# A change to a kernel

A Trainium2 kernel in raw Bass. Each change is traced through the code before it is run; then its result is given, and at the end why.

## The inputs

From the reference program:

~~~python
kernel_name = 'mk_gnn_resnorm_d1_gnn_r16_466f2a'
~~~

The reference program's inputs, by name, type and shape:

~~~text
x: float32 [3125, 128]
src: int32 [100000]
dst: int32 [100000]
edge_type_5: int32 [100000]
L0_gnn_W_Q: float32 [5, 8, 128, 16]
L0_gnn_W_K: float32 [5, 8, 128, 16]
L0_gnn_W_V: float32 [5, 8, 128, 16]
L0_gnn_attn_bias: float32 [5, 8]
L0_gnn_out_proj_w: float32 [128, 128]
L0_gnn_out_proj_b: float32 [128]
L0_gnn_ln_gamma: float32 [128]
L0_gnn_ln_beta: float32 [128]
~~~

## The kernel

This version passes the check below. Parts that the changes do not touch are left out, as marked.

~~~python
import concourse.bass as bass
from concourse import mybir
from contextlib import ExitStack
N = 3125
E = 100000
R = 5
H = 8
D = 16
C = 128
NB = 25
NQ = 196
HQ = 98
NT = 4 * NQ
KEYS = N * R
DUP_ROW = KEYS + 128
ROWS = 16128
QW = C + H
AW = C + H
NEG = -1.0e9
FAR = -1.0e30
EPS = 1e-5
SPAN = 24
SLOTS = 64
LC = H + 1
LAG = 23
KR = 27
OR = 25
PF = 3
SEEK = 250
POOL = 10304
TURNS = (3, 6, 9, 13, 16)
EARLY = (17, 18, 19, 20)
NORMS = (5, 6, 7, 13, 14)
FETCH = 2
F32 = mybir.dt.float32
BF16 = mybir.dt.bfloat16
I32 = mybir.dt.int32
U32 = mybir.dt.uint32
ALU = mybir.AluOpType
ACT = mybir.ActivationFunctionType
AX = mybir.AxisListType
def first_quad(b):
    return max(8 * b - 2, 0)
def last_quad(b):
    return min(8 * b + 9, NQ - 1)
def last_block(q):
    return min((16 * q + 58) // 128, NB - 1)
class Own:
    def __init__(self, sems, inc, per):
        self.sems = sems
        self.inc = inc
        self.per = per
    def wait(self, eng, turn):
        n = len(self.sems)
        if n == 1:
            eng.wait_ge(self.sems[0], (turn + 1) * (self.inc * self.per))
        else:
            eng.wait_ge(self.sems[turn % n], (turn // n + 1) * self.inc * self.per)
    def wait_all(self, eng, times):
        for t in range(max(times - len(self.sems), 0), times):
            self.wait(eng, t)
    def end(self, ins, i):
        sem = self.sems[0] if len(self.sems) == 1 else self.sems[i % len(self.sems)]
        for one in ins if isinstance(ins, list) else [ins]:
            one.then_inc(sem, self.inc)
class Counted:
    def __init__(self, sem, per):
        self.sem = sem
        self.per = per
        self.values = []
    def wait(self, eng, turn):
        eng.wait_ge(self.sem, self.values[turn])
    def wait_all(self, eng, times):
        self.wait(eng, times - 1)
    def end(self, ins, i):
        for one in ins if isinstance(ins, list) else [ins]:
            one.then_inc(self.sem, 1)
class Queues:
    def __init__(self, nc, ctx, parent=None):
        self.nc = nc
        self.ctx = ctx
        self.parent = parent
        self.steps = dict(parent.steps) if parent else {}
        names = ("scalar", "vector", "gpsimd", "tensor")
        self.tick = parent.tick if parent else ctx.enter_context(nc.semaphore("tick"))
        self.counts = parent.counts if parent else {k: ctx.enter_context(nc.semaphore("n_" + k)) for k in names}
        self.count = {}
        self.lists = {"sync": [], "scalar": [], "vector": [], "gpsimd": [], "tensor": []}
    def step(self, eng, name, inc, rolled):
        if name in self.steps:
            return
        inc, n, per = (*inc, 1)[:3] if isinstance(inc, tuple) else (inc, 1, 1)
        if inc == 1 and not rolled:
            self.steps[name] = Counted(self.counts[eng], per)
        else:
            self.steps[name] = Own([self.ctx.enter_context(self.nc.semaphore(f"s_{name}_{k}")) for k in range(n)],
                                   inc, per)
    def loop(self, count, body, rolled):
        for eng, name, inc, _, _ in body:
            self.step(eng, name, inc, rolled)
        for key in self.lists:
            mine = [b for b in body if b[0] == key]
            if not mine:
                continue
            if rolled:
                self.lists[key].append((None, mine, count))
            else:
                for i in range(count):
                    for _, name, inc, after, emit in mine:
                        fixed = [a if len(a) == 3 else (a[0], i + a[1]) for a in after]
                        self.lists[key].append((i, name, fixed, lambda e, i=i, emit=emit: emit(e, i)))
    def once(self, eng, name, inc, after, emit):
        self.step(eng, name, inc, False)
        self.lists[eng].append((-1, name, after, lambda e: emit(e, 0)))
    def at(self, eng, name, inc, turn, after, emit):
        self.step(eng, name, inc, False)
        self.lists[eng].append((turn, name, after, emit))
    def number(self):
        self.count = dict(self.parent.count) if self.parent else dict.fromkeys(self.lists, 0)
        for key, entries in self.lists.items():
            for turn, name, *_ in entries:
                if turn is not None and isinstance(self.steps[name], Counted):
                    one = self.steps[name]
                    self.count[key] += one.per
                    assert turn in (-1, len(one.values)), (name, turn, len(one.values))
                    one.values.append(self.count[key])
    def turn(self, eng, mine, i, key):
        for _, name, _, after, emit in mine:
            for a in after:
                if len(a) == 3:
                    self.steps[a[0]].wait_all(eng, a[2])
                elif a[1] == 0 or not isinstance(i, int) or i + a[1] >= 0:
                    self.steps[a[0]].wait(eng, i + a[1])
            if key == "gpsimd":
                eng.sem_inc(self.tick, 1)
            self.steps[name].end(emit(eng, i), i)
    def emit(self, key, eng):
        for entry in self.lists[key]:
            if entry[0] is None:
                _, mine, count = entry
                self.turn(eng, mine, 0, key)
                with eng.Fori(1, count) as i:
                    self.turn(eng, mine, i, key)
                continue
            turn, name, after, emit = entry
            for a in after:
                if len(a) == 3:
                    self.steps[a[0]].wait_all(eng, a[2])
                elif a[1] >= 0:
                    self.steps[a[0]].wait(eng, a[1])
            self.steps[name].end(emit(eng), max(turn, 0))
class Region:
    def __init__(self, ap):
        self.ap = ap
        self.off = 0
    def take(self, shape, dt=F32, parts=128):
        n = 1
        for k in shape:
            n *= k
        words = n if dt not in (BF16,) else (n + 1) // 2
        a = self.ap[0:parts, self.off:self.off + words]
        self.off += words
        if dt != F32:
            a = a.bitcast(dt)
        names = "abcde"[:len(shape)]
        if len(shape) > 1:
            a = a.rearrange(f"p ({' '.join(names)}) -> p {' '.join(names)}",
                            **{m: k for m, k in zip(names, shape)})
        return a
def build(nc, x, src, dst, typ, wqs, wk, wv, bias, wo, bo, gamma, beta, out):
    ctx = ExitStack()
    with ctx:
        def sb(name, shape, dt=F32):
            return ctx.enter_context(nc.sbuf_tensor(name, shape, dt))
        def ps(name, shape, dt=F32):
            return ctx.enter_context(nc.psum_tensor(name, shape, dt))
        KV = nc.dram_tensor("KVtab", [NB * 640, 2 * C], F32).ap()
        QT = nc.dram_tensor("Qtab", [NB * 640, QW], F32).ap()
        QF = nc.dram_tensor("Qfast", [NB * 640, 3 * C], BF16).ap()
        MX = nc.dram_tensor("MXtab", [ROWS, H], F32).ap()
        ACC = nc.dram_tensor("ACCtab", [ROWS, AW], F32).ap()
        CT = nc.dram_tensor("Ctab", [NB * 640, 48], BF16).ap()
        LB = [nc.dram_tensor(f"Ltab{b}", [(last_quad(b) - first_quad(b) + 1) * 512, LC], F32).ap() for b in range(NB)]
# ... lines 184 to 187 left out
        aggT = sb("aggT", [128, NB * 128 + 32])
        hb = sb("hb", [128, 10, C])
        keyf = sb("keyf", [128, NT])
        kvi = sb("kvi", [128, NT], U32)
        relk = sb("relk", [128, NT], BF16)
        reln = sb("reln", [128, NT], BF16)
        woT = sb("woT", [128, C])
        bb = sb("bb", [128, R, H])
        bob = sb("bob", [128, C])
        gab = sb("gab", [128, C])
# ... lines 198 to 204 left out
        strel = sb("strel", [128, NB], U32)
        n0i = sb("n0i", [1, NQ], I32)
        kbi = sb("kbi", [1, NQ], I32)
        flag = sb("flag", [1, 1], I32)
        pp = [ps(f"pp{i}", [128, 512]) for i in range(8)]
        early = Region(pool[:, :])
        xT = early.take([NB * 128])
        W = early.take([2, R, C])
# ... lines 213 to 234 left out
        stf = temp.take([NB])
        n0f = temp.take([NQ])
        t4 = temp.take([NQ, 4])
        viol = temp.take([4], F32, HQ)
        v196 = temp.take([NQ])
        lim6 = temp.take([NQ])
        v25 = temp.take([2, NB])
        tot = temp.take([8])
# ... lines 243 to 252 left out
        once("gpsimd", "pid", 1, [], lambda e, i: e.iota(
            pid[:, :], [[0, 1]], base=0, channel_multiplier=1, allow_small_or_imprecise_dtypes=True))
        once("gpsimd", "nf", 1, [], lambda e, i: e.iota(
            nf[:, :], [[128, NB]], base=0, channel_multiplier=1, allow_small_or_imprecise_dtypes=True))
# ... lines 257 to 337 left out
        def turn(name, plane, need, before):
            for c in range(2):
                for j in range(4):
                    once("tensor", name, 1, [(need, None, 1), ("id", None, 1)] + before,
                         lambda e, i, c=c, j=j: e.transpose(
                             pp[6 + c][:, j * HQ:(j + 1) * HQ], plane[:, c, j:512:4], ident[0:HQ, 0:HQ]))
        def turned(c):
            return pp[6 + c][:, 0:4 * HQ].rearrange("p (j r) -> p r j", j=4)
        def place(t, c):
            return t[:, c * 4 * HQ:(c + 1) * 4 * HQ].rearrange("p (r j) -> p r j", j=4)
        def first_nodes():
            for c in range(2):
                once("tensor", "tn0", 1, [("fd", None, 1), ("id", None, 1)], lambda e, i, c=c: e.matmul(
                    pp[7][:, c * HQ:(c + 1) * HQ], fd[:, c, 0:1].broadcast_to([HQ, 128]), ident[0:HQ, 0:HQ],
                    start=True, stop=True))
# ... lines 353 to 380 left out
        def violations():
            once("tensor", "vt", 1, [("v1", None, 1), ("v2", None, 1), ("v3r", None, 1), ("ones", None, 1),
                                     ("keyf", None, 2)],
                 lambda e, i: e.matmul(pp[7][0:1, 256:260], ones[0:HQ, :], viol[:, :], start=True, stop=True))
# ... lines 385 to 412 left out
        def lift(e, b, out_, w, r0, r1):
            return e.matmul(out_, xT[:, b * 128:(b + 1) * 128],
                            w[:, r0:r1, :].rearrange("p r c -> p (r c)"), start=True, stop=True)
        def parts(ap):
            return ap.rearrange("p (r c) -> p r c", c=C)
        at = q.at
        def turn_x(b, before):
            P = pp[4 + b % 2][:, 256:384]
            at("tensor", "xt", 1, b, [("xl", None, 2), ("id", None, 1), ("pk2", b - 4), ("xtc", b - 2)],
               lambda e: e.transpose(P, xs[:, b, :], ident[:, :]))
            return lambda: at("scalar", "xtc", 1, b, [("xt", b)] + before, lambda e: e.activation(
                xT[:, b * 128:(b + 1) * 128], P, ACT.Copy))
        def early_q(b, part):
            P = pp[6]
# ... lines 427 to 527 left out
        def _(e):
            run("sync", e)
        @block.scalar
        def _(e):
            run("scalar", e)
        @block.vector
        def _(e):
            run("vector", e)
        @block.gpsimd
        def _(e):
            run("gpsimd", e)
        @block.tensor
        def _(e):
            run("tensor", e)
def general(q, pp, v):
    once, loop = q.once, q.loop
    KV, QT, MX, ACC = v["KV"], v["QT"], v["MX"], v["ACC"]
    keyf, kvi, ident, pid, aggT = (v[k] for k in ("keyf", "kvi", "ident", "pid", "aggT"))
    room = Region(v["ring"][:, :])
    def sb(name, shape, dt=F32):
        return room.take(shape[1:], dt)
# ... lines 549 to 566 left out
    L = sb("g_L", [128, NT * H])
# ... lines 568 to 575 left out
    X = sb("g_X", [128, H, 128])
    mx = sb("g_mx", [128, H])
    ex = sb("g_ex", [128, H])
    EV = sb("g_EV", [128, AW])
    up = sb("g_up", [128, AW])
    KR, LB0, LB1, TT = pp[0][:, 0:128], pp[1], pp[2], pp[3][:, 0:AW]
    at = bass.ds
    def gather(buf, tab, idx):
        return lambda e, i: e.indirect_dma_start(buf[:, :], None, tab, bass.IndirectOffsetOnAxis(idx[:, 0:1], 0))
    def scatter(buf, tab, idx):
        return lambda e, i: e.indirect_dma_start(tab, bass.IndirectOffsetOnAxis(idx[:, 0:1], 0), buf[:, :], None)
    def row_of(col):
        return lambda e, i: e.matmul(KR, col[:, 0:1].broadcast_to([128, 128]), ident[:, :], start=True, stop=True)
    def spread(e, i):
        for h in range(H):
            last = e.matmul((LB0, LB1)[h // 4][:, (h % 4) * 128:(h % 4 + 1) * 128],
                            lg[:, h:h + 1].broadcast_to([128, 128]), ident[:, :], start=True, stop=True)
        return last
# ... lines 594 to 650 left out
    loop(NT, [
# ... lines 652 to 675 left out
        ("gpsimd", "gsa", 16, [("bup", 0), ("bwi", 0), ("bga", 0)], scatter(up, ACC, wi)),
    ], True)
    ca = sb("c_a", [128, R, AW])
    cs = sb("c_s", [128, R, H])
    cg = sb("c_g", [128, C])
    loop(NB, [
# ... lines 682 to 684 left out
        ("vector", "ceps", 1, [("cld", 0), ("cmul", -1)], lambda e, b: e.tensor_scalar(
            cs[:, :, :], ca[:, :, C:AW], 1e-12, None, ALU.add)),
        ("vector", "crec", 1, [("ceps", 0)], lambda e, b: e.reciprocal(cs[:, :, :], cs[:, :, :])),
    ] + [
        ("vector", f"cm{r}", 1, [("crec", 0)], lambda e, b, r=r: e.tensor_tensor(
            ca[:, r, 0:C].rearrange("p (h d) -> p h d", d=D), ca[:, r, 0:C].rearrange("p (h d) -> p h d", d=D),
            cs[:, r, :, None].broadcast_to([128, H, D]), ALU.mult)) for r in range(R)
    ] + [
        ("vector", "cmul", 1, [(f"cm{r}", 0) for r in range(R)] + [("ctr", -1)], lambda e, b: e.tensor_reduce(
# ... lines 694 to 699 left out
def finish(q, pp, v):
# ... lines 701 to 703 left out
    res = room.take([NB, C])
    hb = room.take([2, C])
    st = room.take([2, 6])
    mv = room.take([2, 2])
    sd = room.take([2])
    epst = room.take([1])
    q.once("vector", "feps", 1, [], lambda e, i: e.memset(epst[:, :], EPS))
    def stats(p, src, before):
        return [
            ("vector", f"{p}bs", 1, before, lambda e, b: e.bn_stats(st[:, b % 2, :], src(b))),
            ("vector", f"{p}ba", 1, [(f"{p}bs", 0)], lambda e, b: e.bn_aggr(mv[:, b % 2, :], st[:, b % 2, :])),
            ("scalar", f"{p}sq", 1, [(f"{p}ba", 0), ("feps", None, 1)], lambda e, b: e.activation(
                sd[:, b % 2:b % 2 + 1], mv[:, b % 2, 1:2], ACT.Sqrt, bias=epst[:, 0:1])),
            ("vector", f"{p}rc", 1, [(f"{p}sq", 0)], lambda e, b: e.reciprocal(
                sd[:, b % 2:b % 2 + 1], sd[:, b % 2:b % 2 + 1])),
            ("vector", f"{p}nm", 1, [(f"{p}rc", 0)], lambda e, b: e.tensor_scalar(
                src(b), src(b), mv[:, b % 2, 0:1], sd[:, b % 2:b % 2 + 1], ALU.subtract, ALU.mult)),
        ]
    h = lambda b: hb[:, b % 2, :]
    body = [
        ("tensor", "fo", 1, [("agg", None, NB), ("fh0", -1)], lambda e, b: e.matmul(
            pp[6][:, 0:128], aggT[:, b * 128:(b + 1) * 128], woT[:, :], start=True, stop=True)),
        ("vector", "fh0", 1, [("fo", 0), ("fcp", -1)], lambda e, b: e.tensor_tensor(h(b), pp[6][:, 0:128], bob[:, :], ALU.add)),
        ("vector", "fh1", 1, [("fh0", 0)], lambda e, b: e.tensor_tensor(h(b), h(b), xs[:, b, :], ALU.add)),
    ] + stats("f", h, [("fh1", 0)]) + [
        ("vector", "fg", 1, [("fnm", 0)], lambda e, b: e.tensor_tensor(h(b), h(b), gab[:, :], ALU.mult)),
        ("vector", "fb", 1, [("fg", 0)], lambda e, b: e.tensor_tensor(h(b), h(b), beb[:, :], ALU.add)),
        ("vector", "fx", 1, [("fb", 0)], lambda e, b: e.tensor_tensor(h(b), h(b), xs[:, b, :], ALU.add)),
# ... lines 732 to 738 left out
def fast(q, pp, v):
    q.ends = []
    at = q.at
    ring, xs, aggT, hb, keyf, kvi, relk, reln = (
        v[k] for k in ("ring", "xs", "aggT", "hb", "keyf", "kvi", "relk", "reln"))
    woT, bb, bob, gab, beb, identb, nk, io32, strel, n0i, kbi = (
        v[k] for k in ("woT", "bb", "bob", "gab", "beb", "identb", "nk", "io32", "strel", "n0i", "kbi"))
    wq, ident = v["wq"], v["ident"]
    negb = v["negb"]
# ... lines 748 to 752 left out
    X = room.take([2, H, SLOTS])
# ... lines 754 to 762 left out
    LR = sb("LR", [128, KR, 4, LC])
    lwin = sb("lwin", [128, SLOTS * LC])
    pen = sb("pen", [128, 2, SLOTS])
    mxs = sb("mxs", [128, R, H])
    m2 = sb("m2", [128, R, H])
    sm = sb("sm", [128, R, H])
    c16 = sb("c16", [128, R, 16])
    cres = sb("cres", [128, R, 16])
    cst = sb("cst", [128, R, 3, 16], BF16)
# ... lines 772 to 774 left out
    one = sb("one", [128, 1])
    epst = sb("epst", [128, 1])
    st = sb("st", [128, 2, 6])
    mv = sb("mv", [128, 2, 10, 2])
    sd = sb("sd", [128, 2, 10])
    at("vector", "npid", 1, 0, [("pid", None, 1)], lambda e: e.tensor_scalar(
        npid[:, :], pid[:, :], -1.0, None, ALU.mult))
    at("vector", "one", 1, 0, [], lambda e: e.memset(one[:, :], 1.0))
    at("vector", "eps", 1, 0, [], lambda e: e.memset(epst[:, :], EPS))
    at("vector", "az", 1, 0, [], lambda e: e.memset(aggT[:, :], 0.0))
    regs = {}
    def values(e, key, table, what, k):
        if k % 8 == 0 or (key, what) not in regs:
            base = k - k % 8
            n = min(8, NQ - base)
            if (key, what) not in regs:
                regs[key, what] = [e.alloc_register(f"{what}{m}") for m in range(8)]
            e.load(regs[key, what][:n], table[0:1, base:base + n])
        top = (N - 1) * (5 if table is kbi else 1)
        return e.snap(regs[key, what][k % 8], min_val=0, max_val=top)
    def gathers(k):
        def emit(e):
            return [e.indirect_dma_start(
                kv[:, k % KR, j, :], None, KV, bass.IndirectOffsetOnAxis(kvi[:, 4 * k + j:4 * k + j + 1], 0))
                for j in range(4)]
        at("gpsimd", "kv", (16, 6, 4), k, [("tabk", None, NB), ("woT", None, 1), ("av", k - KR), ("prod", k - KR), ("kv", k - 6)]
           , emit)
    def spread(k):
        def emit(e):
            for j in range(4):
                last = e.matmul(pp[0][:, j * C:(j + 1) * C],
                                relk[:, 4 * k + j:4 * k + j + 1].broadcast_to([128, 128]), identb[:, :],
                                start=True, stop=True)
            return last
        at("tensor", "bc", 1, k, [("relk", None, 1), ("idb", None, 1), ("pk0", None, NB), ("abs", k - 1)], emit)
        at("scalar", "abs", 1, k, [("bc", k), ("npid", 0), ("oh", k - 1), ("tabk", None, NB)],
           lambda e: e.activation(ab[:, :], pp[0][:, :], ACT.Abs, bias=npid[:, 0:1]))
        at("scalar", "oh", 1, k, [("abs", k), ("one", 0), ("ce", k - OR)],
           lambda e: e.activation(ohr[:, k % OR, :], ab[:, :], ACT.Relu, bias=one[:, 0:1], scale=-1.0))
    def load_q(k):
        at("sync", "qw", (16, 3), k, [("tp", None, 2), ("tq", max(last_block(k) - 2, -1)), ("kbi", None, 1), ("qe", k - 2)],
           lambda e: e.dma_start(qwin[:, k % 2, :], QF[bass.ds(values(e, "sync", kbi, "kq", k), 128), :]))
    def make_q(b, turn):
        n = b - 2
        if turn == 0:
            at("tensor", "xq", 1, n, [("pk1", None, NB), ("ql1", n - 1)],
               lambda e: e.transpose(pp[1][:, 0:C], xs[:, b, :], ident[:, :]))
            at("scalar", "xqc", 1, n, [("xq", n), ("qa1", n - 1), ("tabk", None, NB)],
               lambda e: e.activation(xqT[:, :], pp[1][:, 0:C], ACT.Copy, scale=0.25))
            return
        half, part = divmod(turn - 1, 3)
        r0, r1 = (0, 4) if half == 0 else (4, R)
        P = pp[1][:, 0:(r1 - r0) * C]
        sums, cut = (("qa", "qh"), ("qs", "qm"), ("qt", "ql"))[part]
        def emit(e):
            last = e.matmul(P, xqT[:, :], wq[:, r0:r1, :].rearrange("p r c -> p (r c)"), start=True, stop=part == 0)
            for m in range(part):
                last = e.matmul(P.rearrange("p (r c) -> p r c", c=C), negb[:, :], stq[:, r0:r1, m, :],
                                start=False, stop=m == part - 1)
            return last
        before = ("xqc", n) if turn == 1 else (("qh0", "qm0", "ql0", "qh1", "qm1")[turn - 2], n)
        at("tensor", f"{sums}{half}", 1, n, [before, ("wlq", None, 1), ("idn", None, 1)], emit)
        at("scalar", f"{cut}{half}", 1, n, [(f"{sums}{half}", n), ("tq", n - 1)], lambda e: e.activation(
            stq[:, r0:r1, part, :], P.rearrange("p (r c) -> p r c", c=C), ACT.Copy))
        if turn == 6:
            at("sync", "tq", (16, 2), n, [("ql1", n)], lambda e: e.dma_start(
                QF[b * 640:(b + 1) * 640, :].rearrange("(p r) c -> p (r c)", r=R),
                stq[:, :, :, :].rearrange("p r m c -> p (r m c)")))
    def queries(k):
        def emit(e):
            for j in range(4):
                for m in range(3):
                    last = e.matmul(pp[2 + k % 2][:, j * C:(j + 1) * C], ohr[:, k % OR, j * C:(j + 1) * C],
                                    qwin[:, k % 2, m * C:(m + 1) * C], start=(m == 0), stop=(m == 2))
            return last
        at("tensor", "qe", 1, k, [("oh", k), ("qw", k), ("prod", k - 2)], emit)
    def holders(k):
        return [b for b in range(NB) if first_quad(b) <= k <= last_quad(b)]
    written = {}
    def logits(k, part):
        used = [(f"lb{b}", None, last_quad(b) - first_quad(b) + 1) for b in holders(k - KR)] if k >= KR else []
        if part == 0:
            at("vector", "prod", 1, k, [("qe", k), ("kv", k), ("red", k - 1)], lambda e: e.tensor_tensor(
                prod[:, :].rearrange("p (j c) -> p j c", j=4), pp[2 + k % 2][:, :].rearrange("p (j c) -> p j c", j=4),
                kv[:, k % KR, :, 0:C], ALU.mult))
        elif part == 1:
            at("vector", "red", 1, k, [("prod", k), ("ta", k - KR)] + used, lambda e: e.tensor_reduce(
                LR[:, k % KR, :, 0:H], prod[:, :].rearrange("p (j h d) -> p j h d", j=4, d=D), AX.X, ALU.add))
        elif part == 2:
            at("vector", "kc", 1, k, [("keyf", None, 2)] + used, lambda e: e.tensor_copy(
                LR[:, k % KR, :, H], keyf[:, 4 * k:4 * k + 4]))
        else:
            for b in holders(k):
                t = written.get(b, 0)
                written[b] = t + 1
                f = (k - first_quad(b)) * 512
                at("sync", f"lb{b}", 16, t, [("red", k), ("kc", k)], lambda e, b=b, f=f: e.dma_start(
                    LB[b][f:f + 512, :].rearrange("(p j) c -> p (j c)", j=4),
                    LR[:, k % KR, :, :].rearrange("p j c -> p (j c)")))
    def fetch(b):
        n = last_quad(b) - first_quad(b) + 1
        at("gpsimd", "sg", (16, 2), b, [(f"lb{b}", None, n), ("xa", R * b - 1)],
           lambda e: e.indirect_dma_start(lwin[:, :], None, LB[b], bass.IndirectOffsetOnAxis(strel[:, b:b + 1], 0)))
    def maxima(t, part):
        b, r = divmod(t, R)
        win = lwin.rearrange("p (j c) -> p c j", c=LC)
        if part == 0:
            at("vector", "pen", 1, t, [("sg", b), ("xa", t - 2), ("nk", None, 1)], lambda e: e.tensor_scalar(
                pen[:, t % 2, :], win[:, H, :], nk[:, r, b:b + 1], FAR, ALU.not_equal, ALU.mult))
        elif part == 1:
            at("vector", "xa", 1, t, [("pen", t), ("ex", t - 2)], lambda e: e.tensor_tensor(
                X[:, t % 2, :, :], win[:, 0:H, :], pen[:, t % 2, None, :].broadcast_to([128, H, SLOTS]), ALU.add))
        elif part == 2:
            at("vector", "xm", 1, t, [("xa", t), ("ms", t - R)], lambda e: e.tensor_reduce(
                mxs[:, r, :], X[:, t % 2, :, :], AX.X, ALU.max))
        elif part == 3:
            at("vector", "ms", 1, t, [("xm", t), ("mt", t - R)], lambda e: e.tensor_tensor(
                m2[:, r, :], mxs[:, r, :], bb[:, r, :], ALU.add))
        elif part == 4:
            at("vector", "mt", 1, t, [("ms", t), ("ex", t - R), ("cl1", b - 1)],
               lambda e: e.scalar_tensor_tensor(
                   c16[:, r, 0:H], m2[:, r, :], NEG, bb[:, r, :], ALU.max, ALU.subtract))
        else:
            at("vector", "mu", 1, t, [("mt", t)], lambda e: e.tensor_scalar(
                c16[:, r, 0:H], c16[:, r, 0:H], -1.0, None, ALU.mult))
    def exps(t):
        b, r = divmod(t, R)
        def emit(e):
            return [e.activation(X[:, t % 2, h, :], X[:, t % 2, h, :], ACT.Exp, bias=c16[:, r, h:h + 1],
                                 accum_out=sm[:, r, h:h + 1]) for h in range(H)]
        at("scalar", "ex", (1, 1, H), t, [("mu", t), ("ra", b - 1)], emit)
    def constants(b):
        at("vector", "ra", 1, b, [("ex", R * b + R - 1)], lambda e: e.tensor_scalar(
            c16[:, :, H:16], sm[:, :, :], 1e-12, None, ALU.add))
        at("vector", "rb", 1, b, [("ra", b)], lambda e: e.reciprocal(c16[:, :, H:16], c16[:, :, H:16]))
        cs = cst[:, :, :, :]
        at("vector", "ch", 1, b, [("rb", b), ("cw", b - 1)], lambda e: e.tensor_copy(cs[:, :, 0, :], c16[:, :, :]))
        at("vector", "cl0", 1, b, [("ch", b)], lambda e: e.tensor_tensor(
            cres[:, :, :], c16[:, :, :], cs[:, :, 0, :], ALU.subtract))
        at("vector", "cm", 1, b, [("cl0", b)], lambda e: e.tensor_copy(cs[:, :, 1, :], cres[:, :, :]))
        at("vector", "cl1", 1, b, [("cm", b)], lambda e: e.tensor_tensor(
            cs[:, :, 2, :], cres[:, :, :], cs[:, :, 1, :], ALU.subtract))
        at("sync", "cw", (16, 2), b, [("cl1", b)], lambda e: e.dma_start(
            CT[b * 640:(b + 1) * 640, :].rearrange("(p r) c -> p (r c)", r=R),
            cs.rearrange("p r m c -> p (r m c)")))
    def load_c(k):
        n = last_block(k) + 1
        at("sync", "cl", (16, 3), k, [("cw", None, n), ("kbi", None, 1), ("ce", k - 3)],
           lambda e: e.dma_start(cwin[:, k % 3, :], CT[bass.ds(values(e, "sync", kbi, "kc", k), 128), :]))
    def bring(k):
        def emit(e):
            for j in range(4):
                for m in range(3):
                    last = e.matmul(pp[4 + k % 2][:, j * 16:(j + 1) * 16], ohr[:, k % OR, j * C:(j + 1) * C],
                                    cwin[:, k % 3, m * 16:(m + 1) * 16], start=(m == 0), stop=(m == 2))
            return last
        at("tensor", "ce", 1, k, [("oh", k), ("cl", k), ("atn", k - 2)], emit)
    def consts_of(k, lo):
        return pp[4 + k % 2][:, 0:64].rearrange("p (j c) -> p j c", j=4)[:, :, lo:lo + H]
    def shift(k):
        at("vector", "ta", 1, k, [("ce", k), ("te", k - 2), ("red", k)], lambda e: e.tensor_tensor(
            tt[:, k % 2, :, :], LR[:, k % KR, :, 0:H], consts_of(k, 0), ALU.add))
        at("scalar", "te", 1, k, [("ta", k), ("atn", k - 2)], lambda e: e.activation(
            te[:, k % 2, :, :], tt[:, k % 2, :, :], ACT.Exp))
    def weigh(k, part):
        if part == 0:
            at("vector", "on", 1, k, [("reln", None, 2), ("io32", None, 1), ("ag", k - 2)], lambda e: e.tensor_tensor(
                ohn[:, k % 2, :, :], reln[:, 4 * k:4 * k + 4, None].broadcast_to([128, 4, 32]),
                io32[:, None, :].broadcast_to([128, 4, 32]), ALU.is_equal))
        elif part == 1:
            at("vector", "atn", 1, k, [("te", k), ("av", k - 2)], lambda e: e.tensor_tensor(
                te[:, k % 2, :, :], te[:, k % 2, :, :], consts_of(k, H), ALU.mult))
        else:
            at("vector", "av", 1, k, [("atn", k), ("ag", k - 2)], lambda e: e.tensor_tensor(
                av[:, k % 2, :].rearrange("p (j h d) -> p j h d", j=4, d=D),
                kv[:, k % KR, :, C:2 * C].rearrange("p j (h d) -> p j h d", d=D),
                te[:, k % 2, :, :, None].broadcast_to([128, 4, H, D]), ALU.mult))
    def collect(k):
        def emit(e):
            for j in range(4):
                last = e.matmul(pp[6 + k % 2][:, 0:32], av[:, k % 2, j * C:(j + 1) * C], ohn[:, k % 2, j, :],
                                start=(j == 0), stop=(j == 3))
            return last
        at("tensor", "ag", 1, k, [("av", k), ("on", k), ("aa", k - 2)]
           + [("h0", b) for b in range(NB) if last_quad(b) + 1 == k - 2], emit)
    def gather_in(k):
        def emit(e):
            to = aggT[:, bass.ds(values(e, "vector", n0i, "na", k), 32)]
            return e.tensor_tensor(to, to, pp[6 + k % 2][:, 0:32], ALU.add)
        at("vector", "aa", 1, k, [("ag", k), ("az", 0), ("aa", k - 1), ("n0i", None, 1)], emit)
    def project(b):
        P = pp[6 + (last_quad(b) + 1) % 2][:, 128:256]
        m = b % 10
        def emit(e):
            e.matmul(P, aggT[:, b * 128:(b + 1) * 128], woT[:, :], start=True, stop=False)
            return e.matmul(P, one[0:1, 0:1].broadcast_to([1, 128]), bob[0:1, :], start=False, stop=True)
        at("tensor", "fo", 1, b, [("aa", min(last_quad(b) + 1, NQ - 1)), ("woT", None, 1), ("h0", b - 1),
                                  ("one", 0)], emit)
        at("vector", "h0", 1, b, [("fo", b)] + ([("n2", b - 10), ("od", b // 5 - 2)] if b >= 10 else []),
           lambda e: e.tensor_tensor(hb[:, m, :], P, xs[:, b, :], ALU.add))
    def project_stats(b):
        m = b % 10
        at("vector", "b1", 1, b, [("h0", b)], lambda e: e.bn_stats(st[:, 0, :], hb[:, m, :]))
        at("vector", "b2", 1, b, [("b1", b)], lambda e: e.bn_aggr(mv[:, 0, m, :], st[:, 0, :]))
    def root(g, n):
        m = g % 2 * 5
        at("scalar", f"q{n}", 1, g, [(f"b{2 * n}", 5 * g + 4), ("eps", 0)], lambda e: e.activation(
            sd[:, n - 1, m:m + 5], mv[:, n - 1, m:m + 5, 1], ACT.Sqrt, bias=epst[:, 0:1]))
    def inverse(g, n):
        m = g % 2 * 5
        at("vector", f"r{n}", 1, g, [(f"q{n}", g)], lambda e: e.reciprocal(sd[:, n - 1, m:m + 5], sd[:, n - 1, m:m + 5]))
    def norm1(b, part):
        g, m = b // 5, b % 10
        y = hb[:, m, :]
        if part == 0:
            at("vector", "n1", 1, b, [("r1", g)], lambda e: e.scalar_tensor_tensor(
                y, y, mv[:, 0, m, 0:1], gab[:, :], ALU.subtract, ALU.mult))
        elif part == 1:
            at("vector", "g1", 1, b, [("n1", b)], lambda e: e.scalar_tensor_tensor(
                y, y, sd[:, 0, m:m + 1], xs[:, b, :], ALU.mult, ALU.add))
        elif part == 2:
            at("vector", "g2", 1, b, [("g1", b)], lambda e: e.tensor_tensor(y, y, beb[:, :], ALU.add))
        elif part == 3:
            at("vector", "b3", 1, b, [("g2", b)], lambda e: e.bn_stats(st[:, 1, :], y))
        else:
            at("vector", "b4", 1, b, [("b3", b)], lambda e: e.bn_aggr(mv[:, 1, m, :], st[:, 1, :]))
    def norm2(g):
        for m in range(5):
            k = g % 2 * 5 + m
            at("vector", "n2", 1, 5 * g + m, [("r2", g)], lambda e, k=k: e.tensor_scalar(
                hb[:, k, :], hb[:, k, :], mv[:, 1, k, 0:1], sd[:, 1, k:k + 1], ALU.subtract, ALU.mult))
        k = g % 2 * 5
        if g < 4:
            at("sync", "od", 16, g, [("n2", 5 * g + 4)], lambda e: e.dma_start(
                out[640 * g:640 * (g + 1), :].rearrange("(b p) c -> p b c", p=128), hb[:, k:k + 5, :]))
        else:
            at("sync", "od", 16, 4, [("n2", 24)], lambda e: e.dma_start(
                out[2560:3072, :].rearrange("(b p) c -> p b c", p=128), hb[:, 0:4, :]))
            at("sync", "od", 16, 5, [("n2", 24)], lambda e: e.dma_start(out[3072:N, :], hb[0:53, 4, :]))
    for k in range(PF):
        gathers(k)
    load_q(0)
    load_q(1)
    spread(0)
    spread(1)
    queries(0)
    S = NQ + LAG + 22
    first, begin = {}, 0
    for t in range(R * NB):
        begin = max(begin, last_quad(t // R) + 2 + t % R)
        first[begin] = t
        begin += 2 if t % R == R - 1 else 1
    second = {s + 1: t for s, t in first.items()}
    whole = {s + 2: t // R for s, t in first.items() if t % R == R - 1}
    done = {max(last_quad(b) + LAG + 3, 8 * b + LAG + 12): b for b in range(NB)}
    last = {s: b // 5 for s, b in done.items() if b % 5 == 4}
    norms = {}
    for s, g in last.items():
        for m in range(5):
            norms[s + (NORMS if g < 4 else (4, 5, 6, 7, 8))[m]] = 5 * g + m
    after = {s + (NORMS[4] + 2 if g < 4 else 10): g for s, g in last.items()}
    for s in range(S):
        c = s - LAG
        t, u, w = first.get(s), second.get(s), norms.get(s)
        if s + PF < NQ:
            gathers(s + PF)
        for b in range(NB):
            if min(last_quad(b) + FETCH, NQ - 1) == s + PF:
                fetch(b)
        if s + 2 < NQ:
            load_q(s + 2)
        if 0 <= c + 1 < NQ:
            load_c(c + 1)
        if 0 <= c < NQ:
            bring(c)
            shift(c)
        if s + 2 < NQ:
            spread(s + 2)
        if s + 1 < NQ:
            queries(s + 1)
        if 0 <= c - 1 < NQ:
            collect(c - 1)
        if s % 8 < 7 and s // 8 + 2 < NB:
            make_q(s // 8 + 2, s % 8)
        if u is not None:
            for part in (3, 4, 5):
                maxima(u, part)
            exps(u)
        if s - 3 in last:
            inverse(last[s - 3], 1)
        if s - 1 in after:
            inverse(after[s - 1], 2)
            norm2(after[s - 1])
        if s < NQ:
            logits(s, 0)
        if w is not None:
            norm1(w, 0)
        if 0 <= c < NQ:
            weigh(c, 0)
        if s < NQ:
            logits(s, 1)
        if w is not None:
            norm1(w, 1)
        if 0 <= c < NQ:
            weigh(c, 1)
        if s < NQ:
            logits(s, 2)
            logits(s, 3)
        if w is not None:
            norm1(w, 2)
        if t is not None:
            maxima(t, 0)
        if 0 <= c < NQ:
            weigh(c, 2)
        if w is not None:
            norm1(w, 3)
        if t is not None:
            maxima(t, 1)
        if 0 <= c - 1 < NQ:
            gather_in(c - 1)
        if w is not None:
            norm1(w, 4)
        if t is not None:
            maxima(t, 2)
        if s in done:
            project(done[s])
        if s - 1 in done:
            project_stats(done[s - 1])
        if s in whole:
            constants(whole[s])
        if s in after:
            root(after[s], 2)
        if s - 2 in last:
            root(last[s - 2], 1)
    q.ends = [(f"lb{b}", last_quad(b) - first_quad(b) + 1) for b in range(NB)] + [("cw", NB), ("tq", NB - 2), ("tp", 2), ("od", 6)]
_INS = ["x", "src", "dst", "edge_type_5", "L0_gnn_W_Q", "L0_gnn_W_K", "L0_gnn_W_V", "L0_gnn_attn_bias",
        "L0_gnn_out_proj_w", "L0_gnn_out_proj_b", "L0_gnn_ln_gamma", "L0_gnn_ln_beta"]
def kernel(**inputs):
    import numpy as np
    import concourse.bacc as bacc
    from concourse.bass_utils import run_bass_kernel_spmd
    nc = bacc.Bacc("TRN2", target_bir_lowering=False, num_devices=1)
    arrays, args = {}, []
    for name in _INS:
        a = np.ascontiguousarray(inputs[name])
        arrays["in_" + name] = a
        args.append(nc.dram_tensor("in_" + name, a.shape, mybir.dt.from_np(a.dtype), kind="ExternalInput").ap())
    args.append(nc.dram_tensor("out_0", (N, C), F32, kind="ExternalOutput").ap())
    build(nc, *args)
    r = run_bass_kernel_spmd(nc, [arrays], core_ids=[0])
    return r.results[0]["out_0"]
~~~

## The check

Each version is built for the chip and then run in the instruction-level simulator with its race detector on. The run must end, and the outputs must be finite and agree with the reference within bounds. A version can fail by a data race, a semaphore race, a deadlock, NaN or inf, wrong values, a read of memory that it has not written, or a refusal by the build. The simulator fills memory that was never written with NaN and refuses most reads of bytes that still belong to an earlier tile.

## Change 1, to the kernel above

~~~diff
--- before.py
+++ after.py
@@ -30,8 +30,10 @@
 POOL = 10304
 TURNS = (3, 6, 9, 13, 16)
 EARLY = (17, 18, 19, 20)
-NORMS = (5, 6, 7, 13, 14)
+NORMS = (3, 4, 5, 11, 12)
 FETCH = 2
+CATCH = 170
+DOUBLE = (2,)
 F32 = mybir.dt.float32
 BF16 = mybir.dt.bfloat16
 I32 = mybir.dt.int32
@@ -890,19 +892,16 @@
         elif part == 3:
             at("vector", "ms", 1, t, [("xm", t), ("mt", t - R)], lambda e: e.tensor_tensor(
                 m2[:, r, :], mxs[:, r, :], bb[:, r, :], ALU.add))
-        elif part == 4:
+        else:
             at("vector", "mt", 1, t, [("ms", t), ("ex", t - R), ("cl1", b - 1)],
                lambda e: e.scalar_tensor_tensor(
-                   c16[:, r, 0:H], m2[:, r, :], NEG, bb[:, r, :], ALU.max, ALU.subtract))
-        else:
-            at("vector", "mu", 1, t, [("mt", t)], lambda e: e.tensor_scalar(
-                c16[:, r, 0:H], c16[:, r, 0:H], -1.0, None, ALU.mult))
+                   c16[:, r, 0:H], m2[:, r, :], NEG, bb[:, r, :], ALU.max, ALU.subtract, reverse1=True))
     def exps(t):
         b, r = divmod(t, R)
         def emit(e):
             return [e.activation(X[:, t % 2, h, :], X[:, t % 2, h, :], ACT.Exp, bias=c16[:, r, h:h + 1],
                                  accum_out=sm[:, r, h:h + 1]) for h in range(H)]
-        at("scalar", "ex", (1, 1, H), t, [("mu", t), ("ra", b - 1)], emit)
+        at("scalar", "ex", (1, 1, H), t, [("mt", t), ("ra", b - 1)], emit)
     def constants(b):
         at("vector", "ra", 1, b, [("ex", R * b + R - 1)], lambda e: e.tensor_scalar(
             c16[:, :, H:16], sm[:, :, :], 1e-12, None, ALU.add))
@@ -962,6 +961,10 @@
             to = aggT[:, bass.ds(values(e, "vector", n0i, "na", k), 32)]
             return e.tensor_tensor(to, to, pp[6 + k % 2][:, 0:32], ALU.add)
         at("vector", "aa", 1, k, [("ag", k), ("az", 0), ("aa", k - 1), ("n0i", None, 1)], emit)
+    groups = (range(0, 5), range(5, 10), range(10, 15), range(15, 20), range(20, 23), range(23, NB))
+    group = {b: g for g, members in enumerate(groups) for b in members}
+    def span(g):
+        return groups[g][0] % 10, groups[g][-1] % 10 + 1
     def project(b):
         P = pp[6 + (last_quad(b) + 1) % 2][:, 128:256]
         m = b % 10
@@ -970,21 +973,21 @@
             return e.matmul(P, one[0:1, 0:1].broadcast_to([1, 128]), bob[0:1, :], start=False, stop=True)
         at("tensor", "fo", 1, b, [("aa", min(last_quad(b) + 1, NQ - 1)), ("woT", None, 1), ("h0", b - 1),
                                   ("one", 0)], emit)
-        at("vector", "h0", 1, b, [("fo", b)] + ([("n2", b - 10), ("od", b // 5 - 2)] if b >= 10 else []),
+        at("vector", "h0", 1, b, [("fo", b)] + ([("n2", b - 10), ("od", group[b - 10])] if b >= 10 else []),
            lambda e: e.tensor_tensor(hb[:, m, :], P, xs[:, b, :], ALU.add))
     def project_stats(b):
         m = b % 10
         at("vector", "b1", 1, b, [("h0", b)], lambda e: e.bn_stats(st[:, 0, :], hb[:, m, :]))
         at("vector", "b2", 1, b, [("b1", b)], lambda e: e.bn_aggr(mv[:, 0, m, :], st[:, 0, :]))
     def root(g, n):
-        m = g % 2 * 5
-        at("scalar", f"q{n}", 1, g, [(f"b{2 * n}", 5 * g + 4), ("eps", 0)], lambda e: e.activation(
-            sd[:, n - 1, m:m + 5], mv[:, n - 1, m:m + 5, 1], ACT.Sqrt, bias=epst[:, 0:1]))
+        lo, hi = span(g)
+        at("scalar", f"q{n}", 1, g, [(f"b{2 * n}", groups[g][-1]), ("eps", 0)], lambda e: e.activation(
+            sd[:, n - 1, lo:hi], mv[:, n - 1, lo:hi, 1], ACT.Sqrt, bias=epst[:, 0:1]))
     def inverse(g, n):
-        m = g % 2 * 5
-        at("vector", f"r{n}", 1, g, [(f"q{n}", g)], lambda e: e.reciprocal(sd[:, n - 1, m:m + 5], sd[:, n - 1, m:m + 5]))
+        lo, hi = span(g)
+        at("vector", f"r{n}", 1, g, [(f"q{n}", g)], lambda e: e.reciprocal(sd[:, n - 1, lo:hi], sd[:, n - 1, lo:hi]))
     def norm1(b, part):
-        g, m = b // 5, b % 10
+        g, m = group[b], b % 10
         y = hb[:, m, :]
         if part == 0:
             at("vector", "n1", 1, b, [("r1", g)], lambda e: e.scalar_tensor_tensor(
@@ -998,19 +1001,19 @@
             at("vector", "b3", 1, b, [("g2", b)], lambda e: e.bn_stats(st[:, 1, :], y))
         else:
             at("vector", "b4", 1, b, [("b3", b)], lambda e: e.bn_aggr(mv[:, 1, m, :], st[:, 1, :]))
-    def norm2(g):
-        for m in range(5):
-            k = g % 2 * 5 + m
-            at("vector", "n2", 1, 5 * g + m, [("r2", g)], lambda e, k=k: e.tensor_scalar(
-                hb[:, k, :], hb[:, k, :], mv[:, 1, k, 0:1], sd[:, 1, k:k + 1], ALU.subtract, ALU.mult))
-        k = g % 2 * 5
-        if g < 4:
-            at("sync", "od", 16, g, [("n2", 5 * g + 4)], lambda e: e.dma_start(
-                out[640 * g:640 * (g + 1), :].rearrange("(b p) c -> p b c", p=128), hb[:, k:k + 5, :]))
+    def norm2(b):
+        m = b % 10
+        at("vector", "n2", 1, b, [("r2", group[b])], lambda e: e.tensor_scalar(
+            hb[:, m, :], hb[:, m, :], mv[:, 1, m, 0:1], sd[:, 1, m:m + 1], ALU.subtract, ALU.mult))
+    def store(g):
+        lo, hi = span(g)
+        b0 = groups[g][0] * 128
+        if g < 5:
+            at("sync", "od", 16, g, [("n2", groups[g][-1])], lambda e: e.dma_start(
+                out[b0:b0 + (hi - lo) * 128, :].rearrange("(b p) c -> p b c", p=128), hb[:, lo:hi, :]))
         else:
-            at("sync", "od", 16, 4, [("n2", 24)], lambda e: e.dma_start(
-                out[2560:3072, :].rearrange("(b p) c -> p b c", p=128), hb[:, 0:4, :]))
-            at("sync", "od", 16, 5, [("n2", 24)], lambda e: e.dma_start(out[3072:N, :], hb[0:53, 4, :]))
+            at("sync", "od", 16, 5, [("n2", 24)], lambda e: e.dma_start(out[b0:3072, :], hb[:, lo, :]))
+            at("sync", "od", 16, 6, [("n2", 24)], lambda e: e.dma_start(out[3072:N, :], hb[0:53, lo + 1, :]))
     for k in range(PF):
         gathers(k)
     load_q(0)
@@ -1018,7 +1021,6 @@
     spread(0)
     spread(1)
     queries(0)
-    S = NQ + LAG + 22
     first, begin = {}, 0
     for t in range(R * NB):
         begin = max(begin, last_quad(t // R) + 2 + t % R)
@@ -1026,16 +1028,66 @@
         begin += 2 if t % R == R - 1 else 1
     second = {s + 1: t for s, t in first.items()}
     whole = {s + 2: t // R for s, t in first.items() if t % R == R - 1}
-    done = {max(last_quad(b) + LAG + 3, 8 * b + LAG + 12): b for b in range(NB)}
-    last = {s: b // 5 for s, b in done.items() if b % 5 == 4}
-    norms = {}
-    for s, g in last.items():
-        for m in range(5):
-            norms[s + (NORMS if g < 4 else (4, 5, 6, 7, 8))[m]] = 5 * g + m
-    after = {s + (NORMS[4] + 2 if g < 4 else 10): g for s, g in last.items()}
-    for s in range(S):
-        c = s - LAG
-        t, u, w = first.get(s), second.get(s), norms.get(s)
+    known = {b: s for s, b in whole.items()}
+    END = last_quad(NB - 1) + 3
+    sums, c, s = [], 0, 0
+    while c <= END:
+        mine = []
+        for n in range(2 if s >= CATCH and (s % 8 in DOUBLE or s >= NQ - 1) else 1):
+            if s >= LAG and c <= END and (c + 1 >= NQ or known[last_block(c + 1)] < s):
+                mine.append(c)
+                c += 1
+        sums.append(mine)
+        s += 1
+    done, shown = {}, {}
+    for s, mine in enumerate(sums):
+        for c in mine:
+            for b in range(NB):
+                if c == last_quad(b) + 3:
+                    done[c] = b
+                    shown.setdefault(s + 1, []).append(b)
+    todo, queue = {}, []
+    for s in sorted(shown):
+        for b in shown[s]:
+            if b == groups[group[b]][-1]:
+                queue.append((s, group[b]))
+    free = 0
+    for s, g in queue:
+        n = len(groups[g])
+        start = max(s + 1, free)
+        late = g >= 4
+        at_ = [start + 2 + m for m in range(n)] if late else [start + 1 + m for m in NORMS]
+        todo.setdefault(start, []).append(lambda g=g: root(g, 1))
+        todo.setdefault(start + 1, []).append(lambda g=g: inverse(g, 1))
+        for m, k in enumerate(at_):
+            todo.setdefault(k, []).append(("norm", groups[g][m]))
+        k = at_[-1] + 1
+        todo.setdefault(k, []).append(lambda g=g: root(g, 2))
+        todo.setdefault(k + 1, []).append(lambda g=g: inverse(g, 2))
+        for m, b in enumerate(groups[g]):
+            k2 = k + 1 + (0 if late else m)
+            todo.setdefault(k2, []).append(lambda b=b: norm2(b))
+        todo.setdefault(k2, []).append(lambda g=g: store(g))
+        free = k2 + 1
+    def sum_front(c):
+        if c == 0:
+            load_c(0)
+        if c + 1 < NQ:
+            load_c(c + 1)
+        if c < NQ:
+            bring(c)
+            shift(c)
+    def sum_end(c):
+        if 0 <= c - 1 < NQ:
+            gather_in(c - 1)
+        if c in done:
+            project(done[c])
+    for s in range(max([len(sums), *todo, *whole]) + 1):
+        mine = sums[s] if s < len(sums) else []
+        c = mine[0] if mine else NQ + 9
+        t, u = first.get(s), second.get(s)
+        jobs = todo.get(s, [])
+        w = [j[1] for j in jobs if isinstance(j, tuple)]
         if s + PF < NQ:
             gathers(s + PF)
         for b in range(NB):
@@ -1043,11 +1095,7 @@
                 fetch(b)
         if s + 2 < NQ:
             load_q(s + 2)
-        if 0 <= c + 1 < NQ:
-            load_c(c + 1)
-        if 0 <= c < NQ:
-            bring(c)
-            shift(c)
+        sum_front(c)
         if s + 2 < NQ:
             spread(s + 2)
         if s + 1 < NQ:
@@ -1057,56 +1105,55 @@
         if s % 8 < 7 and s // 8 + 2 < NB:
             make_q(s // 8 + 2, s % 8)
         if u is not None:
-            for part in (3, 4, 5):
+            for part in (3, 4):
                 maxima(u, part)
             exps(u)
-        if s - 3 in last:
-            inverse(last[s - 3], 1)
-        if s - 1 in after:
-            inverse(after[s - 1], 2)
-            norm2(after[s - 1])
         if s < NQ:
             logits(s, 0)
-        if w is not None:
-            norm1(w, 0)
-        if 0 <= c < NQ:
+        for b in w:
+            norm1(b, 0)
+        if c < NQ:
             weigh(c, 0)
         if s < NQ:
             logits(s, 1)
-        if w is not None:
-            norm1(w, 1)
-        if 0 <= c < NQ:
+        for b in w:
+            norm1(b, 1)
+        if c < NQ:
             weigh(c, 1)
         if s < NQ:
             logits(s, 2)
             logits(s, 3)
-        if w is not None:
-            norm1(w, 2)
+        for b in w:
+            norm1(b, 2)
         if t is not None:
             maxima(t, 0)
-        if 0 <= c < NQ:
+        if c < NQ:
             weigh(c, 2)
-        if w is not None:
-            norm1(w, 3)
+        for b in w:
+            norm1(b, 3)
         if t is not None:
             maxima(t, 1)
-        if 0 <= c - 1 < NQ:
-            gather_in(c - 1)
-        if w is not None:
-            norm1(w, 4)
+        sum_end(c)
+        for b in w:
+            norm1(b, 4)
         if t is not None:
             maxima(t, 2)
-        if s in done:
-            project(done[s])
-        if s - 1 in done:
-            project_stats(done[s - 1])
+        for c in mine[1:]:
+            sum_front(c)
+            if 0 <= c - 1 < NQ:
+                collect(c - 1)
+            if c < NQ:
+                for part in (0, 1, 2):
+                    weigh(c, part)
+            sum_end(c)
+        for b in shown.get(s, []):
+            project_stats(b)
         if s in whole:
             constants(whole[s])
-        if s in after:
-            root(after[s], 2)
-        if s - 2 in last:
-            root(last[s - 2], 1)
-    q.ends = [(f"lb{b}", last_quad(b) - first_quad(b) + 1) for b in range(NB)] + [("cw", NB), ("tq", NB - 2), ("tp", 2), ("od", 6)]
+        for j in jobs:
+            if not isinstance(j, tuple):
+                j()
+    q.ends = [(f"lb{b}", last_quad(b) - first_quad(b) + 1) for b in range(NB)] + [("cw", NB), ("tq", NB - 2), ("tp", 2), ("od", 7)]
 _INS = ["x", "src", "dst", "edge_type_5", "L0_gnn_W_Q", "L0_gnn_W_K", "L0_gnn_W_V", "L0_gnn_attn_bias",
         "L0_gnn_out_proj_w", "L0_gnn_out_proj_b", "L0_gnn_ln_gamma", "L0_gnn_ln_beta"]
 def kernel(**inputs):
~~~

### Trace

1. Hunks in order.
- Constants: `NORMS` moves earlier; `CATCH`, `DOUBLE` are added.
- `maxima`: the "mu" multiply goes, and "mt" takes `reverse1=True` on `c16`. `exps` now waits on ("mt", t).
- `groups`, `group`, `span` are added: five blocks in groups 0 to 3, three in 4, two in 5.
- `project`: the "od" wait uses `group[b - 10]`. `root` and `inverse` go over `span(g)` of `sd` and `mv`; `norm1` takes its group from `group[b]`.
- `norm2` becomes per block, `store` is split off, and "od" has 7 turns.
- The schedule is rebuilt: `sums`, `done`, `shown`, `todo`, `sum_front`, `sum_end`, with a second sum per step (banks pp[4] to pp[7], `cwin`, `te`, `av`, `ohn`).
- `q.ends` waits for ("od", 7).

2. `c16`. The old pair gave -(max(m2, NEG) - bb). The new line, with the second operation reversed, gives bb - max(m2, NEG), which is the same value exactly in fp32. Does anything still wait on "mu"? The printed waits on this chain are "ex" on ("mt", t) and "ra" on "ex"; none names "mu". "mt" keeps ("ms", t), ("ex", t - R) and ("cl1", b - 1), so overwriting `c16[:, r, 0:H]` stays behind the last reader. Operands are SBUF fp32 as before. The Trainium skill does not describe `reverse1`; the remaining exposure is whether the builder takes that argument.

3. Constants times. `first` puts block b at steps 8b+11 to 8b+15, so `known[b]` = 8b+17 up to b=23 (201). Block 24 begins at 201, ends at 205, and is known at 207.
The test `known[last_block(c + 1)] < s` first needs block b at c = 8b-4.

4. `sums` by hand. s=23 gives c=0 (known[0]=17). One per step follows to s=169, c=146.
- s=170 (170%8=2): 147 and 148; 148 needs known[19]=169 < 170, true.
- s=178: 156, 157; known[20]=177.
- s=185: c=164 needs known[21]=185, false, so an empty step. s=186: 164, 165.
- s=193 is empty; 194: 172, 173; 195: 174, 175; 197: 178, 179.
- 198 to 201 are empty, since c=180 needs known[23]=201. 202: 180, 181; 205: 186, 187.
- 206 and 207 are empty. 208: 188, 189; 211: 194, 195; 212: 196, 197; 213: 198.
The loop ends with 214 entries.

5. Empty steps. `c = mine[0] if mine else NQ + 9` gives 205. `sum_front(205)` does nothing, `collect(204)` is refused by `0 <= c - 1 < NQ`, `weigh` by `c < NQ`, and `sum_end(205)` finds no key in `done`. On resuming, c-1 is the sum not yet collected, so turns of "ag" and "aa" stay consecutive and the `assert turn in (-1, len(one.values))` holds.

6. Can sync block itself? `load_c(c + 1)` waits for "cw" of blocks up to `last_block(c+1)`, and "cw" is on the same queue, added at the end of step `known`. The strict `<` puts it in an earlier step. At s=208, `load_c(189)` and `load_c(190)` need cw 24, issued in 207. `load_c(0)` and `load_c(1)` at s=23 follow block 0 at 17.

7. Double step, s=208, c=188 then 189.
- Tensor: ce 188, ag 187, fo 22, ce 189, ag 188.
- Vector: ta 188, on 188, atn 188, av 188, aa 187, h0 22, ta 189, on 189, atn 189, av 189, aa 188.
- ce 189 waits atn 187 (step 205). te 189 waits ta 189, which follows av 187 on vector, so `te[:, 1]` is not rewritten under that reader.
- ag 188 waits av 188, on 188, aa 186 and h0 22, all emitted earlier. cl 190 waits ce 187.
Each changed wait points back in emission order, so no cycle forms through the second sum.

8. Rings. `oh` at k=s+2 waits ce(s-23); single steps have c=s-23, emitted in `sum_front` before `spread`. After an empty 185, sums through 163 exist, while oh 187 needs only ce 162. `gathers(s + 3)` waits av(s-24), already emitted. "red" waits ta(k-27), also earlier. The lag only shrinks while these still run.

9. Banks 6 and 7. fo b writes columns 128:256 of pp[6 + (last_quad+1)%2].
For b=22 that is pp[6]; fo waits aa 186, and ag 188, the next writer there, waits h0 22.
For b=23, c=196, last_quad 193: pp[6], after aa 194, while ag 195 and aa 195 use pp[7].
For b=24, c=198: pp[6] again, waiting aa 195 and h0 23. The skill's PSUM page says two engines on one bank and quadrant collide; these waits keep writer and reader apart.
`aggT`: an aa after project in vector order follows h0, which waits fo.

10. Group timetable.
- g0: h0 4 at s=67, shown 68, start 69, norms 73, 74, 75, 81, 82, root2 83, inverse and n2 84 to 88, od0 88.
- g1: start 109, od1 128. g2: start 149, od2 168.
- g3: b=19 at c=164, s=186; start 188, norms 192 to 201, od3 207, free 208.
- g4: b=22 at 208, start 210, norms 212 to 214, root2 215, n2 and od4 at 216, free 217.
- g5: b=24 at 213, shown 214, start 217, norms 219, 220, root2 221, n2 and od5, od6 at 222.
Jobs run last in a step, so inverse at start+1 precedes the first norm, and in list order inverse precedes `norm2`, then `store`. The loop bound reaches 222.

11. Could "od", one semaphore with several DMAs, be met by a mixture? h0 10 (s=115) waits 16 before od1 can go out (128). h0 15 (s=155) waits 32 before od2 (168). h0 20 (s=194) waits 48 before od3 (207). Later DMAs depend on n2 entries behind those waits on vector, so later increments cannot fill an earlier threshold; repeats of a wait, such as h0 22 at 208, find it already observed. The final wait is 7*16=112 for exactly five plus two DMAs.

12. Slots. Spans are (0,5), (5,10), (0,5), (5,10), (0,3), (3,5). h0 20 to 24 rewrite slots 0 to 4, after n2(b-10) and od2. q1 of g4 waits b2 22 and touches slots 0 to 2; b2 23 and 24 write slots 3 and 4. Output rows: g4 stores 2560:2944 (three blocks), od5 stores 2944:3072 from slot 3, od6 stores 3072:3125 from 53 partitions of slot 4. All 25 blocks are written once. `st[:, 0, :]` is reused only after b2 of the previous block, since b1 waits the later h0.

13. No ordering gap, wrong slot or cycle was found. The riskiest new access is the second `collect` in a step writing a bank that `project` has just used; ("h0", b) for `last_quad(b) + 1 == k - 2` closes it. Remaining doubt lies in `reverse1` and in unseen users of "mu". `run`, `early_q` and `finish` are partly left out and carry no weight here. The forecast is a pass.

Verdict before the run: it passes the check (chance of passing: 88 in 100).

### Result

The version passed the check.

## Why change 1 passed

A near version deadlocked:

~~~text
DeadlockException: Deadlock detected!
simulate(): machine quiescent with 30 timeline(s) still parked — deadlock:
  core 0 I-13073: parked on SemWait { wait: SyncWait { sync_type: semaphore, id: 104, ant_name: Some("n_tensor"), wait_mode: sem_ge_imm, wait_value: Some(208), wait_reg: None }, receive_overhead_ns: 11 }
  core 0 I-23564: parked on SemWait { wait: SyncWait { sync_type: semaphore, id: 102, ant_name: Some("n_vector"), wait_mode: sem_ge_imm, wait_value: Some(239), wait_reg: None }, receive_overhead_ns: 8 }
[cut]
~~~

From that version to this one:

~~~diff
--- before.py
+++ after.py
@@ -33,6 +33,6 @@
 NORMS = (3, 4, 5, 11, 12)
 FETCH = 2
-CATCH = 140
-DOUBLE = (1, 2, 3)
+CATCH = 170
+DOUBLE = (2,)
 F32 = mybir.dt.float32
 BF16 = mybir.dt.bfloat16
@@ -1034,5 +1034,5 @@
     while c <= END:
         mine = []
-        for n in range(2 if s >= CATCH and (s % 8 in DOUBLE or s >= NQ) else 1):
+        for n in range(2 if s >= CATCH and (s % 8 in DOUBLE or s >= NQ - 1) else 1):
             if s >= LAG and c <= END and (c + 1 >= NQ or known[last_block(c + 1)] < s):
                 mine.append(c)
@@ -1071,4 +1071,6 @@
         free = k2 + 1
     def sum_front(c):
+        if c == 0:
+            load_c(0)
         if c + 1 < NQ:
             load_c(c + 1)
~~~

The riskiest place is the first sum. The old loop ran `load_c(c + 1)` from c = -1, so it issued turn 0 at s = 22. The new `sums` starts at c = 0, so `sum_front` alone would begin with `load_c(1)`. The passing text adds `if c == 0:` and `load_c(0)`.

Without it, `bring(0)` waits ("cl", 0): `sems[0]` at 16. "cl" rotates over three semaphores, so the next increment of `sems[0]` is `load_c(3)`, which waits ("ce", 0), which is `bring(0)` itself. That is a closed cycle. `number` gives no warning, because its turn assert covers only `Counted` steps and "cl" is an `Own`.

The near version lacks those two lines. Its message shows waits on "n_tensor" at 208 and "n_vector" at 239. These are likely waits behind the stalled tensor queue; the printed part does not name the "cl" wait. The other differences, `CATCH`, `DOUBLE` and `NQ - 1`, change only how often a second sum is tried, and `known[last_block(c + 1)] < s` still guards each one that loads constants. They were not run apart from the missing load. The rule, that every waited turn needs an issued producer, comes from the code.

On a chip. No chip run of this version is shown, and a pass in the simulator leaves that open.

The trace in hindsight. The forecast was right. Step 6 decided it, with "`load_c(0)` and `load_c(1)` at s=23 follow block 0 at 17", though it did not say that dropping turn 0 would close a cycle; step 13 ranked the second `collect` as riskiest instead.

Step 12 is false in its reason: "since b1 waits the later h0". In step 213, `sum_end(198)` emits h0 24 before `project_stats(23)` emits b1 23 and b2 23, so that wait does not cover b2 23. What covers it is another wait: in step 214 n1 22 stands behind b2 23 on the vector queue, and g1 22 waits for n1 22 before b1 24 is reached. The conclusion stands.

Step 8's "The lag only shrinks while these still run" is also not exact. After the doubles at 170 and 178 the newest sum lags by 21 steps, and the empty steps 185 and 193 raise that to 22. It never passes 23 while those rings are in use, so the conclusion holds.

The recounted schedule, od counts and slots hold. The pass settles that the builder takes `reverse1` and that no unseen wait on "mu" breaks the build.

To carry over. When a prefetch loop that started one turn early is rewritten to start at turn 0, check that the first turn is still issued, above all where the producer rotates semaphores and no assert counts its turns.
